# A change to a kernel

A Trainium2 kernel in Tile for eight cores. Each change is traced through the code before it is run; then its result is given, and at the end why.

## The inputs

From the reference program:

~~~python
kernel_name = 'mk_seq_postln_d1_jaxref_r4_9938ad'
~~~

The reference program's inputs, by name, type and shape, before any split over the cores:

~~~text
L0_attn_x: bfloat16 [8, 1024, 256]
L0_attn_w_qkv: bfloat16 [256, 768]
L0_attn_w_out: bfloat16 [256, 256]
L0_ffn_fc1_A: bfloat16 [64, 256, 64]
L0_ffn_fc1_B: bfloat16 [64, 64, 1024]
L0_ffn_fc2_A: bfloat16 [64, 1024, 64]
L0_ffn_fc2_B: bfloat16 [64, 64, 256]
L0_ffn_fc1_logits: bfloat16 [64]
L0_ffn_fc2_logits: bfloat16 [64]
~~~

## The kernel

This version passes the check below.

~~~python
import contextlib
import numpy as np
import ml_dtypes
import concourse.bass as bass
from concourse import mybir
from concourse.libnrt import PhysicalAddress, get_dma_mask_from_physical, logical_to_physical_core_id
F32 = mybir.dt.float32
BF = mybir.dt.bfloat16
U32 = mybir.dt.uint32
ALU = mybir.AluOpType
ACTF = mybir.ActivationFunctionType
AX = mybir.AxisListType
P = 128
NT = 8
D = 256
H = 16
HD = 16
FF = 1024
NR = 8
ALL = ("core_a", "core_b", "hbm")
def input_shard_spec():
    return {
        "L0_attn_x": (ALL, None, None),
        "L0_ffn_fc1_A": (None, "core_a", None),
        "L0_ffn_fc1_B": (None, None, ("core_b", "hbm")),
        "L0_ffn_fc2_A": (None, ALL, None),
    }
C_ID, C_COS, C_SIN, C_IOTA, C_LT, C_RQ, C_I = 0, 128, 256, 384, 512, 576, 577
C_SPLIT = 578
C_CAUSAL, C_BLK = 578, 706
C_END = 842
def _tables():
    scale = float(HD ** (-0.25))
    half = HD // 2
    inv = (1.0 / np.float32(10000.0) ** (np.arange(half, dtype=np.float32) / np.float32(half))).astype(np.float32)
    fr = np.arange(NT * P, dtype=np.float32)[:, None] * inv[None, :]
    cos = np.cos(fr).astype(np.float32) * scale
    sin = np.sin(fr).astype(np.float32) * scale
    bt = np.zeros((P, C_END), np.float32)
    for t in range(NT):
        c, s = cos[t * P:(t + 1) * P], sin[t * P:(t + 1) * P]
        bt[:, C_COS + t * 16:C_COS + t * 16 + 16] = np.concatenate([c, c], 1)
        bt[:, C_SIN + t * 16:C_SIN + t * 16 + 16] = np.concatenate([-s, s], 1)
    bt[:, C_ID:C_ID + P] = np.eye(P)
    j, i = np.meshgrid(np.arange(P), np.arange(P), indexing="ij")
    bt[:, C_CAUSAL:C_CAUSAL + P] = (i >= j)
    for h in range(8):
        bt[h * 16:(h + 1) * 16, C_BLK + h * 17:C_BLK + (h + 1) * 17] = 1.0
    ii = np.arange(P)
    bt[:, C_IOTA:C_IOTA + P] = (ii % 32)[None, :]
    bt[:, C_LT:C_LT + 64] = (np.arange(64)[None, :] < ii[:, None])
    bt[:, C_RQ] = ii // 32
    bt[:, C_I] = ii
    return bt.astype(ml_dtypes.bfloat16)
def send(nc, cc, arm, sem, every, mine, out, t0, n):
    lg = arm.logical
    r = lg % NR
    phys = [logical_to_physical_core_id(lg - r + k, arm.node_id_4, trn_type="TRN2") for k in range(NR)]
    masks = [get_dma_mask_from_physical(p, phys[0]) for p in phys]
    dst = PhysicalAddress.from_phys(phys[0])
    cols = slice(t0 * D, (t0 + n) * D)
    if r:
        cc.remote_dma(every[:, r - 1, cols], mine[:, t0:t0 + n, :].rearrange("p t d -> p (t d)"), remote_sem=sem,
                      pid=dst.pnc, routing_id=dst.rid, dma_engine_mask=masks[r])
    else:
        cc.wait_entry_barrier(synchronizes=[])
        cc.wait_inc(sem, sum(m.bit_count() for m in masks[1:]), acquire=[every[:, :, cols]])
        for t in range(t0, t0 + n):
            nc.sync.dma_start(out=out[1:NR, t * P:(t + 1) * P, :].rearrange("r p d -> p r d"),
                              in_=every[:, :, t * D:(t + 1) * D])
def kernel(tc, ins, outs):
    nc = tc.nc
    x_d, wqkv_d, wout_d = ins["L0_attn_x"], ins["L0_attn_w_qkv"], ins["L0_attn_w_out"]
    a1_d, b1_d = ins["L0_ffn_fc1_A"], ins["L0_ffn_fc1_B"]
    a2_d, b2_d = ins["L0_ffn_fc2_A"], ins["L0_ffn_fc2_B"]
    lg = [ins["L0_ffn_fc1_logits"], ins["L0_ffn_fc2_logits"]]
    out = outs[0]
    bt_d = nc.inline_tensor(_tables(), name="ktab_bf")
    ENG = mybir.EngineType
    CH = [list(range(NR))]
    with (
        tc.sbuf_pool(name="pers", bufs=1) as pp,
        tc.sbuf_pool(name="work", bufs=3) as wp,
        tc.psum_pool(name="ps", bufs=1) as ps,
        contextlib.ExitStack() as es,
    ):
        es.enter_context(tc.manual_schedule(engines={ENG.PE, ENG.Activation, ENG.DVE, ENG.Pool}))
        def S(shape, dt=F32, name="s_ps"):
            return ps.tile(shape, dt, name=name, tag="S", bufs=4)
        def O(shape, dt=F32, name="o_ps"):
            return ps.tile(shape, dt, name=name, tag="O", bufs=3)
        tmp = {}
        lrow = pp.tile([64, 2, 64], BF, name="lrow")
        cst = pp.tile([P, 3], F32, name="cst")
        ones = pp.tile([64, P], F32, name="ones")
        bt = pp.tile([P, C_END], BF, name="bt")
        x_sb = pp.tile([P, NT, D], BF, name="x_sb")
        wqkv = pp.tile([P, 2, 768], BF, name="wqkv")
        wout = pp.tile([P, 2, D], BF, name="wout")
        xv = x_d[0].rearrange("(t p) d -> p t d", p=P)
        nc.sync.dma_start(out=x_sb[:, 0:2], in_=xv[:, 0:2])
        nc.scalar.dma_start(out=bt[:, 0:C_SPLIT], in_=bt_d[:, 0:C_SPLIT])
        nc.sync.dma_start(out=wqkv[:], in_=wqkv_d.rearrange("(a p) n -> p a n", p=P))
        for s in range(2):
            nc.gpsimd.dma_start(out=lrow[:, s, :], in_=lg[s].rearrange("(o k) -> o k", o=1).to_broadcast([64, 64]))
        nc.sync.dma_start(out=x_sb[:, 2:4], in_=xv[:, 2:4])
        nc.scalar.dma_start(out=bt[:, C_SPLIT:C_END], in_=bt_d[:, C_SPLIT:C_END])
        nc.sync.dma_start(out=x_sb[:, 4:8], in_=xv[:, 4:8])
        nc.sync.dma_start(out=wout[:], in_=wout_d.rearrange("(a p) n -> p a n", p=P))
        ident = bt[:, C_ID:C_ID + P]
        causal = bt[:, C_CAUSAL:C_CAUSAL + P]
        every = pp.tile([P, NR - 1, NT * D], BF, name="every")
        vaug = pp.tile([P, NT, H, 17], BF, name="vaug")
        qx = [pp.tile([P, 2, D], BF, name=f"qx{i}") for i in range(3)]
        nc.gpsimd.memset(cst[:, 2:3], -0.5)
        nc.gpsimd.memset(ones[:], 1.0)
        nc.gpsimd.memset(vaug[:, :, :, 16:17], 1.0)
        for q in qx:
            nc.gpsimd.memset(q[:], 0.0)
        xT = pp.tile([P, 2, NT, P], BF, name="xT")
        qT = pp.tile([P, 2, 2, NT, P], BF, name="qT")
        kT = pp.tile([P, 2, NT, P], BF, name="kT")
        ktok = pp.tile([P, NT, D], BF, name="ktok")
        def xtr(t, tag, eng):
            xt_ps = tag([P, 2, P], BF, name="xt_ps")
            for a in range(2):
                nc.tensor.transpose(xt_ps[:, a, :], x_sb[:, t, a * P:(a + 1) * P], ident)
            eng(out=xT[:, :, t, :], in_=xt_ps[:])
        lcol = pp.tile([64, 2], F32, name="lcol")
        nmax = pp.tile([64, 2], F32, name="nmax")
        gt = pp.tile([64, 2], F32, name="gt")
        eq = pp.tile([64, 2], F32, name="eq")
        rank = pp.tile([64, 2], F32, name="rank")
        ee = pp.tile([64, 2, 2], F32, name="ee")
        esel = pp.tile([64, 2], F32, name="esel")
        junk = pp.tile([64, 6, 64], F32, name="junk")
        perm = pp.tile([64, 2, P], F32, name="perm")
        permb = pp.tile([64, 2, P], BF, name="permb")
        idx = [(pp.tile([32, 1], U32, name=f"idxa{s}"), pp.tile([P, 1], U32, name=f"idxb{s}")) for s in range(2)]
        wsel = [pp.tile([P, 1], F32, name=f"w{s}") for s in range(2)]
        def topk_a():
            nc.vector.tensor_copy(out=cst[:, 0:2], in_=bt[:, C_RQ:C_RQ + 2])
            for s in range(2):
                nc.vector.scalar_tensor_tensor(out=junk[:, s], in0=lrow[:, s, :], scalar=1.0, in1=ident[0:64, 0:64],
                                               op0=ALU.mult, op1=ALU.mult, accum_out=lcol[:, s:s + 1])
            nc.vector.tensor_reduce(out=nmax[:], in_=lrow[:], axis=AX.X, op=ALU.max, negate=True)
            for s in range(2):
                nc.vector.tensor_scalar(out=junk[:, 4 + s], in0=lrow[:, s, :], scalar1=lcol[:, s:s + 1], scalar2=None,
                                        op0=ALU.is_gt, op1=ALU.add, accum_out=gt[:, s:s + 1])
                nc.vector.scalar_tensor_tensor(out=junk[:, 2 + s], in0=lrow[:, s, :], scalar=lcol[:, s:s + 1],
                                               in1=bt[0:64, C_LT:C_LT + 64], op0=ALU.is_equal, op1=ALU.mult,
                                               accum_out=eq[:, s:s + 1])
            nc.vector.tensor_tensor(out=rank[:], in0=gt[:], in1=eq[:], op=ALU.add)
            for s in range(2):
                nc.vector.tensor_scalar(out=permb[:, s, :], in0=bt[0:64, C_IOTA:C_IOTA + P], scalar1=rank[:, s:s + 1],
                                        scalar2=None, op0=ALU.is_equal)
                nc.scalar.activation(out=ee[:, s, 1:2], in_=lcol[:, s:s + 1], func=ACTF.Exp, bias=nmax[:, s:s + 1])
        def topk_b():
            pi = O([P, 2], name="pi")
            for s in range(2):
                nc.tensor.matmul(pi[:, s:s + 1], lhsT=permb[:, s, :], rhs=bt[0:64, C_I:C_I + 1], start=True, stop=True)
            for s in range(2):
                nc.vector.tensor_copy(out=idx[s][0][:], in_=pi[0:32, s:s + 1])
                nc.vector.tensor_scalar(out=idx[s][1][:], in0=pi[:, s:s + 1], scalar1=4.0, scalar2=cst[:, 0:1],
                                        op0=ALU.mult, op1=ALU.add)
        def topk_c():
            for s in range(2):
                nc.vector.tensor_copy(out=perm[:, s, :], in_=permb[:, s, :])
                nc.vector.scalar_tensor_tensor(out=esel[:, s:s + 1], in0=rank[:, s:s + 1], scalar=31.5,
                                               in1=ee[:, s, 1:2], op0=ALU.is_lt, op1=ALU.mult)
        def topk_pw():
            pw = O([P, 4], name="pw")
            for s in range(2):
                nc.tensor.matmul(pw[:, 2 * s:2 * s + 1], lhsT=perm[:, s, :], rhs=ee[:, s, 1:2], start=True, stop=True)
                nc.tensor.matmul(pw[:, 2 * s + 1:2 * s + 2], lhsT=ones[:], rhs=esel[:, s:s + 1], start=True, stop=True)
            tmp["pw"] = pw
        def topk_d():
            pw = tmp.pop("pw")
            for s in range(2):
                rs = pp.tile([P, 1], F32, name=f"rs{s}")
                nc.vector.reciprocal(out=rs[:], in_=pw[:, 2 * s + 1:2 * s + 2])
                nc.vector.tensor_tensor(out=wsel[s][:], in0=pw[:, 2 * s:2 * s + 1], in1=rs[:], op=ALU.mult)
        abig, bbig = [], []
        RUN = 8192 - 48
        def gathers():
            for s, (ad, bd) in enumerate(((a1_d, b1_d), (a2_d, b2_d))):
                idxa, idxb = idx[s]
                ab = pp.tile([P, 8192], BF, name=f"ab{s}")
                bb = pp.tile([P, 16, 256], BF, name=f"bb{s}")
                for rq in range(4):
                    nc.gpsimd.indirect_dma_start(
                        out=ab[32 * rq:32 * rq + 32, 0:RUN], out_offset=None,
                        in_=ad.rearrange("k d r -> k (d r)"),
                        in_offset=bass.IndirectOffsetOnAxis(ap=idxa[:, 0:1], axis=0),
                        element_offset=rq * 16)
                nc.gpsimd.indirect_dma_start(
                    out=bb[:].rearrange("p a b -> p (a b)"), out_offset=None,
                    in_=bd.rearrange("k (q r) f -> (k q) (r f)", q=4),
                    in_offset=bass.IndirectOffsetOnAxis(ap=idxb[:, 0:1], axis=0))
                abig.append(ab)
                bbig.append(bb)
        def qkv(t):
            qk_ps = S([P, 512], name="qk_ps")
            v_ps = O([P, 256], name="v_ps")
            for a in range(2):
                nc.tensor.matmul(qk_ps[:], lhsT=xT[:, a, t, :], rhs=wqkv[:, a, 0:512], start=(a == 0), stop=(a == 1))
            for a in range(2):
                nc.tensor.matmul(v_ps[:], lhsT=xT[:, a, t, :], rhs=wqkv[:, a, 512:768], start=(a == 0), stop=(a == 1))
            tmp["qkv", t] = (qk_ps, v_ps)
        def evac_qk(t):
            qk = wp.tile([P, 512], BF, name="qk")
            nc.scalar.copy(out=qk[:], in_=tmp["qkv", t][0][:])
            tmp["qk", t] = qk
        def evac_v(t):
            v_ps = tmp.pop(("qkv", t))[1]
            nc.scalar.copy(out=vaug[:, t, :, 0:16], in_=v_ps[:].rearrange("p (h e) -> p h e", h=H))
        def rope(t, pool_add):
            qk = tmp.pop(("qk", t))
            ta = wp.tile([P, 512], BF, name="ta")
            tb = wp.tile([P, 512], BF, name="tb")
            cosv = bt[:, C_COS + t * 16:C_COS + t * 16 + 16].unsqueeze(1).to_broadcast([P, 32, 16])
            nc.vector.tensor_tensor(out=ta[:].rearrange("p (h e) -> p h e", e=16),
                                    in0=qk[:].rearrange("p (h e) -> p h e", e=16), in1=cosv, op=ALU.mult)
            qk4 = qk[:].rearrange("p (h u e) -> p h u e", u=2, e=8)
            tb4 = tb[:].rearrange("p (h u e) -> p h u e", u=2, e=8)
            for u in range(2):
                sv = bt[:, C_SIN + t * 16 + u * 8:C_SIN + t * 16 + u * 8 + 8].unsqueeze(1).to_broadcast([P, 32, 8])
                nc.vector.tensor_tensor(out=tb4[:, :, u, :], in0=qk4[:, :, 1 - u, :], in1=sv, op=ALU.mult)
            tt = wp.tile([P, 512], BF, name="tt")
            (nc.gpsimd if pool_add else nc.vector).tensor_tensor(out=tt[:], in0=ta[:], in1=tb[:], op=ALU.add)
            tmp["tt", t] = tt
        def expo(t):
            tt = tmp["tt", t]
            te = wp.tile([P, 512], BF, name="te")
            nc.scalar.activation(out=te[:], in_=tt[:], func=ACTF.Exp)
            tmp["te", t] = te
        def elu(t):
            tt, te = tmp.pop(("tt", t)), tmp.pop(("te", t))
            t1 = wp.tile([P, 512], BF, name="t1")
            nc.vector.tensor_scalar(out=t1[:], in0=tt[:], scalar1=1.0, scalar2=None, op0=ALU.add)
            tu = wp.tile([P, 512], BF, name="tu")
            nc.vector.tensor_scalar(out=tu[:], in0=te[:], scalar1=1.0, scalar2=None, op0=ALU.min)
            q = qx[t % 3]
            for o in range(2):
                def ev(ap):
                    return ap.rearrange("p (g o e) -> p g o e", o=2, e=16)[:, :, o, :]
                nc.vector.tensor_tensor(out=ev(q[:, o, :]), in0=ev(t1[:, 0:256]), in1=ev(tu[:, 0:256]), op=ALU.max)
            nc.vector.tensor_tensor(out=ktok[:, t, :], in0=t1[:, 256:512], in1=tu[:, 256:512], op=ALU.max)
        def qktr(t):
            q = qx[t % 3]
            tr = (O if t >= NT - 2 else S)([P, 6, P], BF, name="tr_ps")
            for a in range(2):
                for o in range(2):
                    nc.tensor.transpose(tr[:, a * 2 + o, :], q[:, o, a * P:(a + 1) * P], ident)
                nc.tensor.transpose(tr[:, 4 + a, :], ktok[:, t, a * P:(a + 1) * P], ident)
            tmp["tr", t] = tr
        def trevac_q(t):
            nc.vector.tensor_copy(out=qT[:, :, :, t, :].rearrange("p a o k -> p (a o) k"), in_=tmp["tr", t][:, 0:4, :])
        def trevac_k(t):
            nc.scalar.copy(out=kT[:, :, t, :], in_=tmp.pop(("tr", t))[:, 4:6, :])
        def ok(t):
            return 0 <= t < NT
        def a1_period(t, mid=None):
            if ok(t + 2):
                qkv(t + 2)
            if ok(t + 4):
                xtr(t + 4, O, nc.scalar.copy)
            if ok(t + 2):
                evac_qk(t + 2)
            if ok(t - 3):
                trevac_k(t - 3)
            if ok(t):
                rope(t, t >= 4)
                expo(t)
            if ok(t + 2):
                evac_v(t + 2)
            if ok(t - 1):
                elu(t - 1)
                qktr(t - 1)
            if mid:
                mid()
            if ok(t - 2):
                trevac_q(t - 2)
        x1 = pp.tile([P, NT, D], BF, name="x1")
        eps_nh = cst[:, 2:3]
        def ln_stats(key, src_ps):
            st6 = wp.tile([P, 6], F32, name="st6")
            mv = wp.tile([P, 2], F32, name="mv")
            nc.vector.bn_stats(out=st6[:], in_=src_ps)
            nc.vector.bn_aggr(out=mv[:], in_=st6[:])
            tmp[key] = mv
        def ln_rstd(key, neg):
            mv = tmp[key]
            ve = wp.tile([P, 1], F32, name="ve")
            rstd = wp.tile([P, 1], F32, name="rstd")
            nc.gpsimd.tensor_scalar(out=ve[:], in0=mv[:, 1:2], scalar1=1e-5, scalar2=None, op0=ALU.add)
            nc.gpsimd.tensor_tensor(out=rstd[:], in0=ve[:], in1=eps_nh, op=ALU.pow)
            nmr = None
            if neg:
                nmr = wp.tile([P, 1], F32, name="nmr")
                nc.gpsimd.tensor_scalar(out=nmr[:], in0=mv[:, 0:1], scalar1=rstd[:], scalar2=-1.0, op0=ALU.mult,
                                        op1=ALU.mult)
            tmp[key] = (mv, rstd, nmr)
        def scores(t):
            sc = [S([P, 2, 2, P], name="sc") for _ in range(4)]
            for a in range(2):
                for g in range(4):
                    r = slice(32 * g, 32 * g + 32)
                    nc.tensor.matmul(sc[g][:, a, :, :], lhsT=kT[r, a, t, :], rhs=qT[r, a, :, t, :],
                                     start=(a == 0), stop=(a == 1), skip_group_check=True)
            tmp["sc", t] = sc
        def masks_dve(t, g):
            sc, sT = tmp["sc", t], tmp["sT", t]
            nc.vector.tensor_tensor(
                out=sT[:, g].rearrange("p a o k -> p (a o) k"), in0=sc[g][:].rearrange("p a o k -> p (a o) k"),
                in1=causal.unsqueeze(1).to_broadcast([P, 4, P]), op=ALU.mult)
        def masks_pool(t):
            sc = tmp["sc", t]
            sT = wp.tile([P, 4, 2, 2, P], BF, name="sT")
            for g in (2, 3):
                sr = wp.tile([P, 4, P], BF, name="sr", bufs=6)
                nc.scalar.copy(out=sr[:], in_=sc[g][:].rearrange("p a o k -> p (a o) k"))
                nc.gpsimd.affine_select(out=sT[:, g].rearrange("p a o k -> p (a o) k"), in_=sr[:],
                                        pattern=[[0, 4], [1, P]], compare_op=ALU.is_ge, fill=0.0, base=0,
                                        channel_multiplier=-1)
            tmp["sT", t] = sT
        def state(t):
            if t == 0:
                tmp["st_ps"] = ps.tile([P, 2, 136], F32, name="st_ps", tag="ST", bufs=1)
            for a in range(2):
                nc.tensor.matmul(tmp["st_ps"][:, a, :], lhsT=ktok[:, t, a * P:(a + 1) * P],
                                 rhs=vaug[:, t, a * 8:(a + 1) * 8, :],
                                 start=(t == 0 and a == 0), stop=True, skip_group_check=True)
        def stmask(t):
            st = wp.tile([P, 2, 136], BF, name="st")
            nc.vector.tensor_tensor(out=st[:], in0=tmp["st_ps"][:],
                                    in1=bt[:, C_BLK:C_BLK + 136].unsqueeze(1).to_broadcast([P, 2, 136]), op=ALU.mult)
            tmp["st", t] = st
        def inter(t):
            ot = O([P, 512], name="o_ps")
            tmp["ot", t] = ot
            tmp["o", t] = o_ps = ot[:, 0:272].rearrange("p (h e) -> p h e", e=17)
            if t == 0:
                return
            st = tmp.pop(("st", t))
            for a in range(2):
                for o in range(2):
                    nc.tensor.matmul(ot[:, a * 136:(a + 1) * 136], lhsT=qT[:, a, o, t, :], rhs=st[:, a, :],
                                     start=(a == 0 and o == 0), stop=False, skip_group_check=True)
        def pv(t):
            o_ps = tmp["o", t]
            first = t == 0
            sT = tmp.pop(("sT", t))
            for g in (0, 1, 2, 3):
                for a in range(2):
                    for o in range(2):
                        h = a * 8 + 2 * g + o
                        last = (g == 3 and a == 1 and o == 1)
                        nc.tensor.matmul(o_ps[:, h, :], lhsT=sT[:, g, a, o, :], rhs=vaug[:, t, h, :],
                                         start=first, stop=last, skip_group_check=True)
                        first = False
        def den(t):
            dn = wp.tile([P, H], F32, name="dn")
            nc.vector.tensor_scalar(out=dn[:], in0=tmp["o", t][:, :, 16], scalar1=1e-6, scalar2=None, op0=ALU.max)
            tmp["dn", t] = dn
        def rec(t):
            rc = wp.tile([P, H], F32, name="rc")
            nc.vector.reciprocal(out=rc[:], in_=tmp.pop(("dn", t))[:])
            tmp["rc", t] = rc
        def obm(t):
            o_ps = tmp.pop(("o", t))
            ob = wp.tile([P, D], BF, name="ob")
            nc.vector.tensor_tensor(out=ob[:].rearrange("p (h e) -> p h e", e=16), in0=o_ps[:, :, 0:16],
                                    in1=tmp.pop(("rc", t))[:].unsqueeze(2).to_broadcast([P, H, 16]), op=ALU.mult)
            tmp["ob", t] = ob
        def bnst(key, src_ps):
            st6 = wp.tile([P, 6], F32, name="st6")
            nc.vector.bn_stats(out=st6[:], in_=src_ps)
            tmp[key] = st6
        def bnag(key):
            mv = wp.tile([P, 2], F32, name="mv")
            nc.vector.bn_aggr(out=mv[:], in_=tmp[key][:])
            tmp[key] = mv
        def otr(t):
            ob = tmp.pop(("ob", t))
            ot = tmp["ot", t][:, 288:416].bitcast(BF).rearrange("p (a k) -> p a k", a=2)
            for a in range(2):
                nc.tensor.transpose(ot[:, a, :], ob[:, a * P:(a + 1) * P], ident)
            tmp["ott", t] = ot
        def oTcopy(t):
            oT = wp.tile([P, 2, P], BF, name="oT")
            nc.scalar.copy(out=oT[:], in_=tmp.pop(("ott", t)))
            tmp["oT", t] = oT
        def wo(t):
            oT = tmp.pop(("oT", t))
            y = tmp.pop(("ot", t))[:, 0:256]
            for a in range(2):
                nc.tensor.matmul(y, lhsT=oT[:, a, :], rhs=wout[:, a, :], start=(a == 0), stop=False,
                                 skip_group_check=True)
            for a in range(2):
                nc.tensor.matmul(y[:, a * P:(a + 1) * P], lhsT=xT[:, a, t, :], rhs=ident, start=False,
                                 stop=(a == 1), skip_group_check=True)
            tmp["y", t] = y
        def x1norm(t):
            mv, rstd, nmr = tmp.pop(("mva", t))
            y = tmp.pop(("y", t))
            nc.scalar.activation(out=x1[:, t, :], in_=y, func=ACTF.Identity, bias=nmr[:], scale=rstd[:])
        def a2_period(t, mid=None, dve=None, pe=None):
            if ok(t - 1):
                den(t - 1)
                rec(t - 1)
                obm(t - 1)
                otr(t - 1)
            if ok(t):
                masks_pool(t)
                masks_dve(t, 0)
                masks_dve(t, 1)
                if t < NT - 1:
                    state(t)
                    stmask(t + 1)
            if ok(t - 1):
                oTcopy(t - 1)
            if ok(t + 1):
                scores(t + 1)
            if mid:
                mid()
            if ok(t - 1):
                wo(t - 1)
            if ok(t):
                inter(t)
                pv(t)
            if ok(t - 1):
                bnst(("mva", t - 1), tmp["y", t - 1])
                bnag(("mva", t - 1))
                ln_rstd(("mva", t - 1), True)
            if ok(t - 2):
                x1norm(t - 2)
            if dve:
                dve()
            if pe:
                pe()
        wmine = pp.tile([P, 512], BF, name="wmine")
        wall = pp.tile([P, NR, 512], BF, name="wall")
        asc = [pp.tile([P, P, 16], BF, name=f"asc{s}") for s in range(2)]
        def ascale(s):
            nc.vector.tensor_scalar(out=asc[s][:], in0=abig[s][:].rearrange("p (d r) -> p d r", r=64)[:, :, 0:16],
                                    scalar1=wsel[s][:], scalar2=None, op0=ALU.mult)
        def compose(s, r0, r1):
            w_ps = O([P, 256], name="w_ps")
            for r in range(r0, r1):
                nc.tensor.matmul(w_ps[:], lhsT=asc[s][:, :, r], rhs=bbig[s][:, r, :], start=(r == r0),
                                 stop=(r == r1 - 1))
            if r0 == 0:
                wh = wp.tile([P, 256], F32, name="wh")
                nc.scalar.copy(out=wh[:], in_=w_ps[:])
                tmp["wh"] = wh
            else:
                nc.vector.tensor_tensor(out=wmine[:, s * 256:(s + 1) * 256], in0=w_ps[:], in1=tmp.pop("wh")[:],
                                        op=ALU.add)
        def wgather():
            with tc.collective(replica_groups=CH, shared_outs=[wall[:]], sems=1) as cc:
                (recv,) = cc.sems
                inc = cc.remote_dma_broadcast_einops(wall[:], wmine[:], remote_sem=recv, repeat="R p f -> S p R f")
                cc.wait_inc(recv, inc, acquire=[wall[:]])
        mine = pp.tile([P, NT, D], BF, name="mine")
        def x1tr(t):
            x1t_ps = ps.tile([P, 2, P], BF, name="x1t_ps", tag="ST", bufs=1)
            for a in range(2):
                nc.tensor.transpose(x1t_ps[:, a, :], x1[:, t, a * P:(a + 1) * P], ident)
            x1T = wp.tile([P, 2, P], BF, name="x1T")
            nc.vector.tensor_copy(out=x1T[:], in_=x1t_ps[:])
            tmp["x1T", t] = x1T
        def ffn1(t):
            x1T = tmp["x1T", t]
            hT = wp.tile([P, 8, P], BF, name="hT")
            for hf in range(2):
                h_ps = S([P, 4, P], name="h_ps")
                for j in range(4):
                    ft_i = hf * 4 + j
                    for a in range(2):
                        c0 = (ft_i % 2) * P
                        nc.tensor.matmul(h_ps[:, j, :], lhsT=wall[:, a * 4 + ft_i // 2, c0:c0 + P], rhs=x1T[:, a, :],
                                         start=(j == 0 and a == 0), stop=(a == 1), skip_group_check=True)
                nc.scalar.activation(out=hT[:, hf * 4:(hf + 1) * 4, :], in_=h_ps[:], func=ACTF.Gelu_apprx_tanh)
            tmp["hT", t] = hT
        def ffn2(t):
            x1T, hT = tmp.pop(("x1T", t)), tmp.pop(("hT", t))
            y_ps = O([P, D], name="y2_ps")
            for f in range(8):
                nc.tensor.matmul(y_ps[:], lhsT=hT[:, f, :], rhs=wall[:, f, 256:512], start=(f == 0), stop=(f == 7))
            tmp["y2", t] = y_ps
        def fnorm(t):
            y_ps = tmp.pop(("y2", t))
            yr = wp.tile([P, D], F32, name="yr")
            nc.vector.tensor_tensor(out=yr[:], in0=y_ps[:], in1=x1[:, t, :], op=ALU.add)
            bnst(("mvf", t), yr[:])
            bnag(("mvf", t))
            ln_rstd(("mvf", t), False)
            mv, rstd, _ = tmp.pop(("mvf", t))
            nc.vector.tensor_scalar(out=mine[:, t, :], in0=yr[:], scalar1=mv[:, 0:1], scalar2=rstd[:],
                                    op0=ALU.subtract, op1=ALU.mult)
        PIECES = [(0, 2), (2, 2), (4, 2), (6, 1), (7, 1)]
        def send_piece(cc, i):
            t0, n = PIECES[i]
            nc.sync.dma_start(out=out[0, t0 * P:(t0 + n) * P, :].rearrange("(t p) d -> p t d", p=P),
                              in_=mine[:, t0:t0 + n, :])
            for arm in tc.SwitchCoreId([ENG.Pool, ENG.SP], n=256):
                send(nc, cc, arm, cc.sems[i], every, mine, out, t0, n)
        xtr(0, O, nc.vector.tensor_copy)
        xtr(1, O, nc.scalar.copy)
        topk_a()
        qkv(0)
        evac_qk(0)
        evac_v(0)
        xtr(2, O, nc.scalar.copy)
        topk_b()
        gathers()
        qkv(1)
        evac_qk(1)
        evac_v(1)
        xtr(3, O, nc.scalar.copy)
        for t in range(0, NT):
            mid = {2: topk_c, 3: topk_pw, 4: topk_d}.get(t)
            a1_period(t, mid)
        a2_period(-1)
        a1_period(NT)
        a2_period(0, mid=lambda: a1_period(NT + 1))
        a2_period(1, mid=lambda: a1_period(NT + 2), dve=lambda: ascale(0))
        a2_period(2, pe=lambda: compose(0, 0, 8))
        a2_period(3, pe=lambda: compose(0, 8, 16), dve=lambda: ascale(1))
        a2_period(4, pe=lambda: compose(1, 0, 8))
        a2_period(5, pe=lambda: compose(1, 8, 16))
        wgather()
        a2_period(6)
        a2_period(7)
        cc2 = es.enter_context(tc.collective(replica_groups=CH, shared_outs=[every[:]], sems=len(PIECES)))
        a2_period(8)
        a2_period(9)
        nxt = 0
        for t in range(-2, NT + 2):
            if ok(t + 2):
                x1tr(t + 2)
            if ok(t + 1):
                ffn1(t + 1)
            if ok(t):
                ffn2(t)
            if ok(t - 1):
                fnorm(t - 1)
            if nxt < len(PIECES) and sum(PIECES[nxt]) <= t:
                send_piece(cc2, nxt)
                nxt += 1
~~~

## The check

Each version is built for the chip and then run in the instruction-level simulator with its race detector on. The run must end, and the outputs must be finite and agree with the reference within bounds. A version can fail by a data race, a semaphore race, a deadlock, NaN or inf, wrong values, a read of memory that it has not written, or a refusal by the build. The simulator fills memory that was never written with NaN and refuses most reads of bytes that still belong to an earlier tile. Tile gives a tile its slot at its first write; tiles of one tag take their slots in the order in which the code first writes them, while other ready work may be reordered; a deadlock over slots is found when the kernel is built.

## Change 1, to the kernel above

~~~diff
--- before.py
+++ after.py
@@ -406,39 +406,43 @@
             y = tmp.pop(("y", t))
             nc.scalar.activation(out=x1[:, t, :], in_=y, func=ACTF.Identity, bias=nmr[:], scale=rstd[:])
         def a2_period(t, mid=None, dve=None, pe=None):
+            if ok(t):
+                masks_dve(t, 0)
+            if ok(t - 2):
+                bnst(("mva", t - 2), tmp["y", t - 2])
+            if ok(t):
+                masks_dve(t, 1)
+            if ok(t - 2):
+                bnag(("mva", t - 2))
+                ln_rstd(("mva", t - 2), True)
+            if ok(t) and t < NT - 1:
+                state(t)
+            if ok(t + 1):
+                scores(t + 1)
+            if ok(t - 2):
+                x1norm(t - 2)
+            if ok(t + 1):
+                masks_pool(t + 1)
+            if mid:
+                mid()
             if ok(t - 1):
                 den(t - 1)
                 rec(t - 1)
                 obm(t - 1)
-                otr(t - 1)
-            if ok(t):
-                masks_pool(t)
-                masks_dve(t, 0)
-                masks_dve(t, 1)
-                if t < NT - 1:
-                    state(t)
-                    stmask(t + 1)
-            if ok(t - 1):
-                oTcopy(t - 1)
-            if ok(t + 1):
-                scores(t + 1)
-            if mid:
-                mid()
-            if ok(t - 1):
-                wo(t - 1)
             if ok(t):
                 inter(t)
                 pv(t)
-            if ok(t - 1):
-                bnst(("mva", t - 1), tmp["y", t - 1])
-                bnag(("mva", t - 1))
-                ln_rstd(("mva", t - 1), True)
-            if ok(t - 2):
-                x1norm(t - 2)
+            if ok(t) and t < NT - 1:
+                stmask(t + 1)
             if dve:
                 dve()
+            if ok(t - 1):
+                otr(t - 1)
+                oTcopy(t - 1)
             if pe:
                 pe()
+            if ok(t - 1):
+                wo(t - 1)
         wmine = pp.tile([P, 512], BF, name="wmine")
         wall = pp.tile([P, NR, 512], BF, name="wall")
         asc = [pp.tile([P, P, 16], BF, name=f"asc{s}") for s in range(2)]
~~~

### Trace

1. The diff has one hunk: the body of `a2_period` is reordered, and no helper or driver call changes.
   - `masks_dve(t, 0/1)` moves to the front. It reads `sc` (tag S, 4 banks) and writes `sT`.
   - `bnst/bnag/ln_rstd` move from t-1 to t-2, ahead of `x1norm(t - 2)`. They read `y`, which lies in an O tile.
   - `state(t)` is split from `stmask(t + 1)` (tag ST, one bank).
   - `scores(t + 1)` (tag S) now comes before `den/rec/obm(t - 1)`.
   - `masks_pool(t)` becomes `masks_pool(t + 1)`, after the scores. It is an ACT copy from `sc[2]`, `sc[3]` into `sr`, then a Pool select into `sT`.
   - `otr`, `oTcopy` and `wo` move behind `inter`, `pv` and `stmask`; `pe()` sits between `oTcopy` and `wo`.

2. Are the names there when read? `masks_dve(0, 0)` in period 0 needs `tmp["sc", 0]` and `tmp["sT", 0]`. Period -1 runs `scores(0)` and `masks_pool(0)`, because `ok(t + 1)` holds at t = -1. In period 4, `tmp["y", 2]` was set by `wo(2)` at the end of period 3. In period 9, `bnst` reads `y` of 7, set by `wo(7)` in period 8, and `x1norm(7)` follows. `stmask(t + 1)` in period t precedes `inter(t + 1)`. Names close.

3. Steady S slots: `scores(t + 1)` needs all four S slots. In period 3 these are held by `sc` of 3. Its groups 2 and 3 were copied by `masks_pool(3)` in period 2, and groups 0 and 1 are read by `masks_dve(3, ·)` earlier in period 3. Every reader precedes `scores(4)`, so the steady trip closes.

4. First trip, period -1: which S tiles are still live when `scores(0)` is written? The drawn order is `for t in range(0, NT): a1_period(t, mid)`, then `a2_period(-1)`, then `a1_period(NT)`. In `qktr`, `(O if t >= NT - 2 else S)` puts `tr` of 0 to 5 in S and of 6 and 7 in O. `tr` of 5 is written by `qktr(5)` in `a1_period(6)`.
   - `trevac_q(5)` runs in `a1_period(7)`.
   - `trevac_k(t - 3)` with t = 7 evacuates only 4. `trevac_k(5)` runs in `a1_period(8)`, which is written after `a2_period(-1)`.
   So one of the four S banks still belongs to `tr` of 5 at `scores(0)`. The last `qk_ps`, of 7, is written in `a1_period(5)` and read by `evac_qk(7)` there, so it is free.

5. Does that hold already stop the code before the change? There `a2_period(-1)` held only `scores(0)` of any effect. PE would stop at the tile that needs the bank of `tr` 5. ACT's next listed work is `trevac_k(5)`, which needs `qktr(5)`, long done. ACT frees the bank and PE goes on. `masks_pool(0)` came later, in `a2_period(0)`. The old order closes by that sequence.

6. The same place after the change: the ACT work written in order is now
   - `nc.scalar.copy(out=sr[:], in_=sc[g][:]...)` for g = 2, then g = 3, from `masks_pool(0)` in period -1;
   - then `nc.scalar.copy(out=kT[:, :, t, :], in_=tmp.pop(("tr", t))[:, 4:6, :])` for t = 5, in `a1_period(8)`.
   The copy of `sc[2]` reads both `a` halves. In `scores`, the loop is `for a in range(2): for g in range(4)`, so the a = 1 matmul into `sc[2]` comes after the a = 0 matmul into `sc[3]`. The a = 0 pass is the first write of all four `sc` tiles, so it needs all four S slots.

7. The cycle: PE cannot write one of `sc[0..3]` at a = 0 until the slot of `tr` 5 is released. The release needs `trevac_k(5)` on ACT. In written order that ACT instruction stands behind the copy of `sc[2]`. That copy needs the a = 1 matmul, which stands behind the blocked a = 0 matmul on PE. PE waits for ACT and ACT waits for PE.

8. Could reordering break the cycle? `es.enter_context(tc.manual_schedule(engines={ENG.PE, ENG.Activation, ENG.DVE, ENG.Pool}))` names both engines, so by its name their streams keep the written order. The body of `manual_schedule` is not printed; its name and the listed engines are the only evidence. The Trainium skill (PSUM page) says ScalarE's queue is strict FIFO, and that TensorE matmuls start and complete in program order, so the chip will not rescue that order. A builder free to lift `trevac_k(5)` ahead would. A fifth bank for tag S is no way out: tag S has `bufs=4`, O has 3 and ST has 1, which make the 8 banks.

9. Remaining places, O slots: `inter(t)` opens `ot` of t. In period 2, `x1norm(0)` is issued earlier and frees `ot` of 0. Then `ot` of 1, `ot` of 2 and the `w_ps` of `compose(0, 0, 8)` make three, which fits. `w_ps` is drained by a copy on ACT or an add on DVE directly after it. `tr` 6 and 7 in O are evacuated on ACT by the `mid` calls of periods 0 and 1, before `inter(0)` and `inter(1)`. No cycle there.

10. Sharing inside one `ot` bank: `otr(t - 1)` transposes into columns 288 to 416 and clears the written bits of the bank. By then `den` and `obm` of t-1 wait on the finished `pv(t - 1)`, and `otr` needs `ob`, which `obm` writes. `wo` begins with `start=(a == 0)` on columns 0 to 256 after `oTcopy`, whose result it reads. No accumulation is open, so values close.

11. ST and `sT`: `state(t + 1)` in the next period follows `stmask(t + 1)`, which reads the same bank, and that dependency is traceable. `sT` has 3 slots; when `masks_pool(t + 1)` writes a new one, only `sT` of t is still unread by `pv`. Both close.

12. Weighing: the cycle of steps 4 to 7 arises at the first period of the new schedule and depends on no timing, only on PE and ACT keeping written order. It would be met while the build places slots. No other fault was found. The forecast is a deadlock over the S slots between `scores(0)`, `masks_pool(0)` and `trevac_k(5)`; the remaining doubt is the unprinted scheduler of step 8.

Verdict before the run: it deadlocks (chance of passing: 6 in 100).

### Result

The version deadlocked.

~~~text
concourse.bass_interp.DeadlockException: Deadlock detected!
Tile sc_515 (needed by I-519, InstMatmult from kernel.py::309) is waiting for a slot of tag 'S' of pool 'ps' (bufs=4); all of that tag's slots are held by sc_512, sc_513, sc_514, tr_ps_479.
If the tiles on a line above must be live at the same time, raise bufs= for their tag or give some of them another tag.
Core 0, ins I-520, InstMatmult from kernel.py::309 deadlocked waiting for instruction I-519, InstMatmult from kernel.py::309 to start in instruction I-520
Core 0, ins I-521, InstMatmult from kernel.py::309 deadlocked waiting for instruction I-520, InstMatmult from kernel.py::309 to start in instruction I-521
Core 0, ins I-526, InstTensorCopy from kernel.py::322 deadlocked waiting for instruction I-522, InstMatmult from kernel.py::309 to complete in instruction I-526
Core 0, ins I-527, InstTensorScalarAffineSelect from kernel.py::323 deadlocked waiting for instruction I-526, InstTensorCopy from kernel.py::322 to complete in instruction I-527
Core 0, ins I-529, InstTensorCopy from kernel.py::322 deadlocked waiting for instruction I-519, InstMatmult from kernel.py::309 to complete in instruction I-529
Core 0, ins I-529, InstTensorCopy from kernel.py::322 deadlocked waiting for instruction I-526, InstTensorCopy fro
~~~

## Trying a fix

Steps 4 to 7 found this: `tr_ps_479` is `tr` of 5, holding the fourth S slot from `sc_515`. I-519 is the a = 0 matmul of g = 3; copy I-526 waits for I-522, a = 1 of g = 2. The repair puts `trevac_k(5)` ahead of `masks_pool(0)`.

~~~diff
--- before.py
+++ after.py
@@ -527,6 +527,6 @@
             mid = {2: topk_c, 3: topk_pw, 4: topk_d}.get(t)
             a1_period(t, mid)
+        a1_period(NT)
         a2_period(-1)
-        a1_period(NT)
         a2_period(0, mid=lambda: a1_period(NT + 1))
         a2_period(1, mid=lambda: a1_period(NT + 2), dve=lambda: ascale(0))
~~~

With the two calls swapped, `trevac_k(5)` needs finished transposes and `trevac_q(5)` already ran, so all four S slots come free before `scores(0)`. The new order puts `qktr(7)` ahead of `scores(0)`, but `tr` of 6 and 7 take two of three O slots, and `inter(0)` takes the third. Later periods recycle S and O after their listed readers. The remaining risk is a second fault that the early deadlock hid. Chance of passing: 91 in 100.

The patched version passed the check.

The run confirms that the call swap closes the slot cycle and that the deadlock hid no second fault that this check finds; the patched version was not run on a chip. It cures the fault and gives up only writing `scores(0)` and `masks_pool(0)` ahead of `a1_period(NT)`. Moving `trevac_k(5)` into `a1_period(7)` would also put it first. One sentence of the forecast is wrong: `inter(0)` takes no O slot, because at t = 0 it returns before its matmuls. `pv(0)` makes the first write of that tile, and the third slot is free for it even while `tr` of 6 and 7 hold the other two.

## Why change 1 failed

The rule that decides the case is that an engine named in `manual_schedule` keeps its written order. The name and the listed engines suggest it, and both runs fit it.

Before the change, `masks_pool(0)` came in `a2_period(0)`, after `a1_period(NT)`. PE could stop at `scores(0)`, but ACT met the release of the bank before any copy of the scores.

On a chip. The build stops while the instructions are being ordered, so no program exists and nothing reaches a chip.

The trace in hindsight. The forecast was right, by the right cause. Steps 4 to 7 decided it, and they hold. Step 8 rested on the unprinted body of `manual_schedule`; the first result settles that `trevac_k(5)` was not lifted ahead of the copies. The trace named no second fault, and the patched version passed, with the new order inside `a2_period` untouched.

To carry over. When a change moves a reader on one engine earlier in a hand-ordered schedule, list the tiles still holding that tag's slots at that point, and check that no instruction that must release one has to wait for the blocked write, either through the written order of its engine, as here, or through a chain of waits over other engines.
